# A change to a kernel

A Trainium2 kernel in raw Bass. Each change is traced through the code before it is run; then its result is given, and at the end why.

## The inputs

From the reference program:

~~~python
kernel_name = 'mk_seq_postln_d1_jaxref_r4_38ffe3'
~~~

The reference program's inputs, by name, type and shape:

~~~text
L0_attn_x: float32 [8, 1024, 256]
L0_attn_qkv_w: float32 [768, 256]
L0_attn_proj_w: float32 [256, 256]
L0_attn_proj_b: float32 [256]
L0_attn_curvature: float32 [1, 4, 1, 1]
L0_ffn_scores: float32 [1024, 8]
L0_ffn_expert_weights: float32 [1024, 2]
L0_ffn_expert_indices: int32 [1024, 2]
L0_ffn_w1: float32 [8, 256, 1024]
L0_ffn_w2: float32 [8, 1024, 256]
L0_ffn_bias: float32 [256]
~~~

## The kernel

This version passes the check below. Parts that the changes do not touch are left out, as marked.

~~~python
from contextlib import ExitStack
import numpy as np
import concourse.bass as bass
from concourse import mybir
F32 = mybir.dt.float32
BF16 = mybir.dt.bfloat16
I32 = mybir.dt.int32
ALU = mybir.AluOpType
ACT = mybir.ActivationFunctionType
AX = mybir.AxisListType
P = 128
B, T, C = 8, 1024, 256
H, HD = 16, 16
N_DOT, N_HYP = 6, 4
N_COS = H - N_DOT - N_HYP
HYP0, COS0 = N_DOT, N_DOT + N_HYP
NT = T // P
CK = C // P
HB = 512
GW = P // HD
QPART = (0, 0, 1, 0, 2, 1)
KPART = (0, 1, 0, 2, 0, 1)
NPAIR = len(QPART)
KR = NPAIR * HD
NE, TOPK, FF = 8, 2, 1024
N_TOK = 1024
NROW = N_TOK * TOPK
NTILE = NROW // P + NE - 1
NCOL = NT * TOPK
TINY = 1e-24
HYP_GROUP = tuple(range(HYP0, COS0))
GROUPS = ((12, 13, 14, 15), (10, 11, 4, 5), (0, 1, 2, 3), HYP_GROUP)
PACKED = tuple(h for g in GROUPS for h in g)
VW = 32
class Event:
    def __init__(self, ctx, nc, name, per=1, step=1, carried=False):
        self.sem = ctx.enter_context(nc.semaphore(name))
        self.per, self.step, self.carried = per, step, carried
    def start(self, engine):
        assert self.carried
        engine.sem_inc(self.sem, self.per * self.step)
    def at(self, turn, k=0):
        return turn * (self.per * self.step) + (k + 1 + self.per * self.carried) * self.step
    def before(self, turn, k=0):
        assert self.carried
        return turn * (self.per * self.step) + (k + 1) * self.step
def hold(engine, semaphore, value, passed):
    engine.wait_ge(semaphore, value)
    engine.sem_inc(passed, 1)
def project(nc, io, qk_parts, t_parts, v_rows, route):
    with ExitStack() as ctx:
        def sb(name, shape, dt=F32):
            return ctx.enter_context(nc.sbuf_tensor(name, shape, dt))
        def ev(name, per=1, step=1, carried=False):
            return Event(ctx, nc, name, per, step, carried)
        G = 4
        W_COL = (1, 0, 2, 3)
        SPLIT = (1, 0, 2, 3)
# ... lines 59 to 92 left out
        slot = [ctx.enter_context(nc.psum_tensor(f"p_ps{i}", [P, 2 * HB], F32)) for i in range(4)]
        list_here = ctx.enter_context(nc.semaphore("p_list_here"))
        list_step = ctx.enter_context(nc.semaphore("p_list_step"))
        counted = ctx.enter_context(nc.semaphore("p_counted"))
        zeroed = ctx.enter_context(nc.semaphore("p_zeroed"))
        rows_clear = ctx.enter_context(nc.semaphore("p_rows_clear"))
        consts = ctx.enter_context(nc.semaphore("p_consts"))
        NCONST = 9
        setup_dve = ctx.enter_context(nc.semaphore("p_setup_dve"))
# ... lines 102 to 122 left out
        def _(sp):
# ... lines 124 to 134 left out
            def store_parts(b, k):
                g = SPLIT[k]
                sp.wait_ge(lo_ready.sem, lo_ready.at(b, k))
                half = P if g in (0, 3) else 0
                sp.dma_start(qk_parts[bass.ds(b, 1), g // 2, :, half:half + P, :]
                             .rearrange("o s p t -> p (o s) t"), parts[:, k % 2]) \
                    .then_inc(parts_sent[k % 2].sem, 16)
            def store_rest(b):
                sp.wait_ge(v_copied.sem, v_copied.at(b, 1))
                sp.dma_start(v_rows[bass.ds(b, 1)].rearrange("o p f -> (o p) f"),
                             vt[:].rearrange("p g n h w -> p (g n h w)")).then_inc(v_sent.sem, 16)
                sp.wait_ge(r_step.sem, r_step.at(b, 8))
                sp.dma_start(t_parts[bass.ds(b, 1)].rearrange("o r s t -> (o r) s t"), tp[0:2 * N_HYP]) \
                    .then_inc(tp_sent.sem, 16)
            def load_x(b):
                sp.wait_ge(x_turned.sem, x_turned.before(b, 1))
                sp.dma_start(xin[:], io["x"][bass.ds(b, 1)].rearrange("o (n p) c -> p (o n) c", p=P)) \
                    .then_inc(x_here.sem, 16)
# ... lines 153 to 170 left out
        def _(pe):
# ... lines 172 to 176 left out
            pe.matmul(slot[0][:, 0:P], lists[:, 0, :], mine[:].rearrange("p e n -> p (e n)"), start=True, stop=True)
            pe.matmul(slot[0][:, HB:HB + P], lists[:, 1, :], mine[:].rearrange("p e n -> p (e n)"), start=True, stop=True) \
                .then_inc(counted, 1)
            pe.wait_ge(list_step, 5)
            pe.wait_ge(consts, 16 * NCONST)
            def turn(b, first=False):
# ... lines 183 to 185 left out
                def turn_x(c, ps):
                    for n in range(NT):
                        m = pe.transpose(ps[:, n * P:(n + 1) * P], xin[:, n, c * P:(c + 1) * P], ident[:])
                    m.then_inc(x_turned.sem, 1)
                def product(g, swapped, ps):
                    o = (2 * C if swapped else 0) + W_COL[g] * P
                    for c in range(CK):
                        for t in range(0, T, HB):
                            m = pe.matmul(ps[:, t:t + HB], w[:, c, o:o + P], xT[:, c, t:t + HB],
                                          start=(c == 0), stop=(c == CK - 1))
                    m.then_inc(qk_ready.sem, 1)
                def values(half, ps):
                    for n in range(4):
                        tok = (half * 4 + n) * P
                        for c in range(CK):
                            m = pe.matmul(ps[:, n * C:(n + 1) * C], xT[:, c, tok:tok + P], w[:, c, 4 * C:5 * C],
                                          start=(c == 0), stop=(c == CK - 1))
                    m.then_inc(v_ready.sem, 1)
# ... lines 204 to 216 left out
                def norms(g):
                    for t in range(0, T, HB):
                        m = pe.matmul(slot[1][:, t:t + HB], blk[:], sq[:, g, t:t + HB], start=True, stop=True)
                    m.then_inc(norm_ready.sem, 1)
                norms(0)
# ... lines 222 to 235 left out
                norms(3)
                for t in range(0, T, HB):
                    for g in range(G):
                        m = pe.matmul(slot[0][0:16, t:t + HB], rowind[:, g, :], sq[:, g, t:t + HB],
                                      start=(g == 0), stop=(g == G - 1))
                m.then_inc(rows_ready.sem, 1)
# ... lines 242 to 245 left out
        def _(act):
            act.preload_act_table_set("natural_log_exp_and_others")
            act.wait_ge(consts, 16 * NCONST)
            def roots(d):
                act.wait_ge(ra_ready.sem, ra_ready.at(d))
                act.activation(rr[:], ra[:], ACT.Ln).then_inc(r_ln.sem, 1)
                act.wait_ge(r_ln.sem, r_ln.at(d))
                act.activation(rr[:], rr[:], ACT.Exp, scale=-0.5).then_inc(r_exp.sem, 1)
            def inverse_norms(b, k):
                act.wait_ge(fac_max.sem, fac_max.at(b, k))
                act.activation(fac[:], fac[:], ACT.Ln).then_inc(fac_ln.sem, 1)
                act.wait_ge(fac_ln.sem, fac_ln.at(b, k))
                act.activation(fac[:], fac[:], ACT.Exp, scale=-0.5).then_inc(fac_exp.sem, 1)
            def square(b, g):
                act.wait_ge(rot_ready.sem, rot_ready.at(b, g))
                act.activation(sq[:, g, :], rot[:, g, :], ACT.Square).then_inc(sq_ready.sem, 1)
            def high_and_middle(b, k):
                g, sent = SPLIT[k], parts_sent[k % 2]
                if g in (0, 3):
                    act.wait_ge(scaled.sem, scaled.at(b, g // 3))
                act.wait_ge(sent.sem, sent.before(b, 1) if k < 2 else sent.at(b, 0))
                act.activation(parts[:, k % 2, 0, :], rot[:, g, :], ACT.Copy).then_inc(hi_ready.sem, 1)
                act.wait_ge(rest_ready.sem, rest_ready.at(b, k))
                act.activation(parts[:, k % 2, 1, :], rest[:], ACT.Copy).then_inc(mid_ready.sem, 1)
# ... lines 270 to 292 left out
        def _(dve):
# ... lines 294 to 304 left out
            dve.tensor_copy(cnt[:, 0].rearrange("p e n -> p (e n)"), slot[0][:, 0:P]).then_inc(list_step, 1)
            dve.tensor_copy(cnt[:, 1].rearrange("p e n -> p (e n)"), slot[0][:, HB:HB + P]).then_inc(list_step, 1)
            dve.wait_ge(list_step, 4)
            dve.tensor_tensor_scan(cnt[:, 2].rearrange("p e n -> p (e n)"), lists[:, 3, :],
# ... lines 309 to 350 left out
            def turn(b, first=False):
                def rotate(g):
                    tab = tabs if g < 2 else ktabs[:, g - 2]
                    ps = (slot[1], slot[2], slot[3], slot[0], slot[2], slot[3], slot[0], slot[1])
                    dve.wait_ge(rot_ready.sem, rot_ready.at(b, g - 1) if g else rot_ready.before(b, G - 1))
                    for i in range(2):
                        dve.wait_ge(qk_ready.sem, qk_ready.at(b, 2 * g + i))
# ... lines 358 to 364 left out
                def cut(k):
                    g = SPLIT[k]
                    buf = parts[:, k % 2]
                    dve.wait_ge(hi_ready.sem, hi_ready.at(b, k))
                    dve.tensor_tensor(rest[:], rot[:, g, :], buf[:, 0, :], ALU.subtract).then_inc(rest_ready.sem, 1)
                    dve.wait_ge(mid_ready.sem, mid_ready.at(b, k))
                    dve.tensor_tensor(buf[:, 2, :], rest[:], buf[:, 1, :], ALU.subtract).then_inc(lo_ready.sem, 1)
                    dve.wait_ge(lo_ready.sem, lo_ready.at(b, k))
# ... lines 373 to 398 left out
            def clamp_norms(b, k):
                if k:
                    dve.wait_ge(scaled.sem, scaled.at(b, 0))
                dve.wait_ge(norm_ready.sem, norm_ready.at(b, k))
                dve.tensor_scalar(fac[:], slot[1][:], TINY, nhyp[:, 0:1], ALU.max, ALU.add).then_inc(fac_max.sem, 1)
            def scale(b, k):
                g = 3 * k
                dve.wait_ge(fac_exp.sem, fac_exp.at(b, k))
                dve.wait_ge(sq_ready.sem, sq_ready.at(b, g))
                dve.wait_ge(rot_ready.sem, rot_ready.at(b, g))
                dve.tensor_tensor(rot[:, g, :], rot[:, g, :], fac[:], ALU.mult).then_inc(scaled.sem, 1)
                dve.wait_ge(scaled.sem, scaled.at(b, k))
            def clamp_rows(d):
                dve.wait_ge(rows_ready.sem, rows_ready.at(d))
                dve.tensor_scalar(ra[:], slot[0][0:16, :], radd[:, 0:1], TINY, ALU.add, ALU.max) \
                    .then_inc(ra_ready.sem, 1)
            def step(d, k, ins):
                ins.then_inc(r_step.sem, 1)
                dve.wait_ge(r_step.sem, r_step.at(d, k))
            def inverse_roots(d):
                dve.wait_ge(r_exp.sem, r_exp.at(d))
                step(d, 0, dve.tensor_tensor(rt[:], ra[:], rr[:], ALU.mult))
                step(d, 1, dve.tensor_tensor(rt[:], rt[:], rr[:], ALU.mult))
                step(d, 2, dve.tensor_scalar(rt[:], rt[:], -0.5, 1.5, ALU.mult, ALU.add))
                step(d, 3, dve.tensor_tensor(rr[:], rr[:], rt[:], ALU.mult))
            def cut_roots(d):
                step(d, 4, dve.tensor_tensor(rt[:], ra[:], rr[:], ALU.mult))
                dve.wait_ge(tp_sent.sem, tp_sent.before(d))
                step(d, 5, dve.tensor_copy(tp[:, 0, :], rt[:]))
                step(d, 6, dve.tensor_tensor(ra[:], rt[:], tp[:, 0, :], ALU.subtract))
                step(d, 7, dve.tensor_copy(tp[:, 1, :], ra[:]))
                step(d, 8, dve.tensor_tensor(tp[:, 2, :], ra[:], tp[:, 1, :], ALU.subtract))
# ... lines 431 to 436 left out
def attend(nc, io, qk_parts, t_parts, v_rows, m_parts, x_mid, route):
    with ExitStack() as ctx:
        def sb(name, shape, dt=F32):
            return ctx.enter_context(nc.sbuf_tensor(name, shape, dt))
        def ev(name, per=1, step=1, carried=False):
            return Event(ctx, nc, name, per, step, carried)
        def sem(name):
            return ctx.enter_context(nc.semaphore(name))
        def psum(name):
            return ctx.enter_context(nc.psum_tensor(name, [P, HB], F32))
        NQ, NSLOT = 36, 4
        def quad(u):
            g, v = divmod(u, 12)
            c, j = (0, v) if v < 4 else (1, v - 4)
            t0 = max(HB * c, P * j)
            return g, c, j, t0, HB * (c + 1) - t0
        def pieces(i):
            w = P * (i + 1)
            return [(s0, min(HB, w - s0)) for s0 in range(0, w, HB)]
        def rows_of(h):
            if h < N_DOT:
                return KR + 3
            return KR + NPAIR if h < COS0 else KR
        def scale_of(h):
            return float(HD) ** (-0.5 if h < N_DOT else 0.5)
        NU, QH, GK = 8, 32, 64
        UW = 17 * 2 * GK
        NMIN = 6
        def unit(n):
            e, odd = divmod(n, 2)
            return e, (NT * 2 - 1 - 2 * e - odd, 2 * e + odd)
        def segments(n):
            found, at = [], 0
            for g in unit(n)[1]:
                for half in range(2):
                    w = GK * (g + 1)
                    found.append((g, half, at, [(s0, min(HB, w - s0)) for s0 in range(0, w, HB)]))
                    at += w
            return found
        MIN_COL = {(0, 0): 2, (0, 1): 0, (1, 0): 3, (1, 1): 1, (2, 0): 4, (3, 0): 5}
        def key_blocks(g):
            return [(j, min(P, GK * (g + 1) - P * j)) for j in range(g // 2 + 1)]
        def turns(n, part):
            blocks = key_blocks(unit(n)[1][part])
            return [blocks[q:q + 2] for q in range(0, len(blocks), 2)]
        def home(n, part, j):
            e = unit(n)[0]
            tile = (NT - 1 - e, e)[part]
            if j == tile:
                return NT - 1 + part
            return j + (NT - 1 - e) * part
        HYP_TILES = [t for e in range(NT // 2) for t in (NT - 1 - e, e)]
        work = [[[] for _ in range(NSLOT)] for _ in range(NQ)]
        def spread(u, items):
            for i, item in enumerate(items):
                work[u][i * NSLOT // len(items)].append(item)
        VALUES = 2
        LEAD, SPAN = 12, 122
        wrapped = set()
        def put(at, item):
            if at >= NQ * NSLOT:
                at -= NQ * NSLOT
                wrapped.add(item)
            work[at // NSLOT][at % NSLOT].append(item)
# ... lines 501 to 504 left out
        for n in range(NU):
            ready = LEAD + SPAN * n // (NU - 1)
            args = [("argument", n, k, pc) for k, seg in enumerate(segments(n)) for pc in range(len(seg[3]))]
            span = 2 * len(args) if n else 8
            for a, item in enumerate(args):
                put(ready - span + a * span // len(args), item)
            put(ready, ("square", n))
            put(ready + 4, ("log_square", n))
            put(ready + 6, ("root", n))
            put(ready + 8, ("add_root", n))
            put(ready + 13, ("log_sum", n))
            put(ready + 15, ("log_distance", n))
            put(ready + 17, ("inverse", n))
            put(ready + 19, ("row_bias", n))
            for k in range(4):
                put(ready + 20 + 2 * k, ("hyp_exp", n, k))
            for part, masked, turned in ((0, 23, 28), (1, 28, 33)):
                put(ready + masked, ("mask", n, part))
                for q in range(len(turns(n, part))):
                    put(ready + turned + q, ("turn", n, part, q))
            if n % 2:
                for part in range(2):
                    put(ready + 37 + part, ("hyp_values", HYP_TILES[n - 1 + part]))
        ROUNDS = (((4, 5), 1, 2, 7), ((0, 1, 2, 3), 2, 9, 12))
        MAXIMA = [[(h, i, pc, s0, w) for h in hs for i in range(NT) for pc, (s0, w) in enumerate(pieces(i))]
                  for hs, _, _, _ in ROUNDS]
        for r, (_, _, first_step, steps) in enumerate(ROUNDS):
            for u in range(steps):
                spread(first_step + u, [("maximum", r, m) for m in range(len(MAXIMA[r]))
                                        if m * steps // len(MAXIMA[r]) == u])
            work[first_step + steps][1].append(("join_maxima", r))
            work[first_step + steps][3].append(("turn_maxima", r))
        def columns_of(r):
            hs = ROUNDS[r][0]
            return hs[0] * NT, (hs[-1] + 1) * NT
        SUMS = {0: 119, 1: 123, 2: 143, 5: 150, 6: 154, 7: 158, 3: 178, 4: 181}
        for n, at in SUMS.items():
            put(at, ("turn_sums", n))
        put(41, ("unstage",))
        for k, n in enumerate(SUMS):
            put(38 + 8 * k, ("turn_rows", n))
            put(42 + 8 * k, ("project", n))
            put(46 + 8 * k, ("statistics", 0, n, n + 1))
        for at, item in ((25, ("shift",)), (104, ("variance", 0)), (107, ("inverse_root", 0)), (112, ("newton", 0)),
                         (112, ("normalize", 0)), (116, ("mid_out",)), (121, ("add_bias",)),
                         (122, ("statistics", 1, 0, 2)), (123, ("statistics", 1, 2, 4)), (124, ("statistics", 1, 4, 6)),
                         (125, ("statistics", 1, 6, 8)), (126, ("variance", 1)), (128, ("inverse_root", 1)),
                         (130, ("newton", 1)), (130, ("normalize", 1)), (136, ("rows_out",)), (143, ("rows_in",))):
            put(at, item)
        RINGED = ("argument", "maximum", "turn_maxima", "turn_rows", "project", "turn_sums", "turn", "hyp_values")
        ringed = [item for step in work for slot in step for item in slot if item[0] in RINGED]
        WB = 3
        MORE = -len(ringed) % WB
        n_wide = len(ringed) + MORE
        m_item = ringed.index(("turn_maxima", 1))
        wide = {item: x + MORE * (x > m_item) for x, item in enumerate(ringed)}
        last_argument = [item for item in ringed if item[0] == "argument"][-1]
        LATE = ("turn_rows", "project", "statistics", "variance", "inverse_root", "newton", "normalize", "add_bias", "mid_out",
                "rows_out", "shift")
        def is_late(item):
            return item[0] in LATE or item in wrapped
        tail = [("shift",)] + [item for step in work for slot in step for item in slot if item in wrapped]
        tail += [("turn_rows", 0)]
        for n in range(NT):
            tail += [("turn_rows", n + 1)] * (n + 1 < NT) + [("project", n), ("statistics", 0, n, n + 1)]
        tail += [("variance", 0), ("inverse_root", 0), ("newton", 0), ("normalize", 0), ("mid_out",),
                 ("add_bias",), ("statistics", 1, 0, NT), ("variance", 1), ("inverse_root", 1), ("newton", 1),
                 ("normalize", 1), ("rows_out",)]
        tail_wide = {item: x for x, item in enumerate([it for it in tail if it[0] in RINGED])}
        RB = 3
        def last_turn(n, part=1):
            return "turn", n, part, len(turns(n, part)) - 1
        def ring(b, d, item, index):
            return (b, index[item]) if is_late(item) else (d, wide[item])
        def ring_before(event, b, item):
            return (event.at if is_late(item) else event.before)(b, wide[item])
        def r_before(n):
            if n >= RB:
                return n - RB, False
            return max(m for m in range(NU) if m % RB == n % RB), True
        ident = sb("a_ident", [P, P])
        identb = sb("a_identb", [P, P], BF16)
        masks = sb("a_masks", [P, 2, P])
        masksb = sb("a_masksb", [P, 2, P], BF16)
        hmasks = sb("a_hmasks", [P, 2, 2, GK])
        hmaskb = sb("a_hmaskb", [P, 2, GK], BF16)
        curv = sb("a_curv", [P, 1])
        root = sb("a_root", [P, 5])
        wproj = sb("a_wproj", [P, CK, C])
        bias = sb("a_bias", [P, C])
        bias2 = sb("a_bias2", [P, C])
        Qb = sb("a_Q", [P, H, T], BF16)
        Kb = sb("a_K", [P, H, T], BF16)
        V = sb("a_V", [P, 4, NT, 4, VW])
        PT = sb("a_PT", [P, 2, 4, HB])
        mx = sb("a_mx", [P, 2, N_DOT * NT])
        M_ROWS = 4 * NT
        mneg = sb("a_mneg", [P, N_DOT * NT])
        mpart = sb("a_mpart", [M_ROWS, 2, 3, P], BF16)
        Z = sb("a_Z", [P, 2, UW + NMIN])
        R = sb("a_R", [P, RB, UW + NMIN])
        nb = sb("a_nb", [P, 2, 4])
        PTh = sb("a_PTh", [P, NT + 1, 4, P])
        O = sb("a_O", [P, 4, T])
        early = sb("a_early", [P, HB])
        X = sb("a_X", [P, NT, C])
        Y = sb("a_Y", [P, NT, H, HD])
        rden = sb("a_rden", [P, 2, H])
        YT = sb("a_YT", [P, 2, CK, P])
        st = sb("a_st", [P, NT, 6])
        mv = sb("a_mv", [P, NT, 2])
        rs = sb("a_rs", [P, 3, NT])
        tiny = sb("a_tiny", [P, 1])
        first = sb("a_first", [P, C])
        sB = [ctx.enter_context(nc.psum_tensor(f"a_s{i}", [P, 2, HB], F32)) for i in range(2)]
        oB = psum("a_o")
        wB = [psum(f"a_w{i}") for i in range(WB)]
        consts, setup, act_setup = sem("a_consts"), sem("a_setup"), sem("a_act_setup")
        dve_passed, pool_passed, sp_passed = sem("a_dve_passed"), sem("a_pool_passed"), sem("a_sp_passed")
        pe_passed = sem("a_pe_passed")
        NCONST = 8
        NLOAD = {0: 12, 1: 24, 2: 12, 3: 24}
        qk_here = {g: ev(f"a_qk_here{g}", 1, 16 * NLOAD[g]) for g in range(4)}
        m_sent = ev("a_m_sent", 2, 16)
        m_here = [ev(f"a_m_here{r}", 1, 16 * len(hs)) for r, (hs, _, _, _) in enumerate(ROUNDS)]
        v_here = {g: ev(f"a_v_here{g}", 1, 16) for g in range(4)}
        x_here, x_ready = ev("a_x_here", 1, 16), ev("a_x_ready")
        score = ev("a_score", NQ * 2, carried=True)
        prob = ev("a_prob", NQ * 2, carried=True)
        valued = ev("a_valued", NQ, carried=True)
        o_copied, o_moved = ev("a_o_copied", 6, carried=True), ev("a_o_moved", carried=True)
        wide_full, wide_free = ev("a_wide_full", n_wide, carried=True), ev("a_wide_free", n_wide, carried=True)
        m_step = ev("a_m_step", 10)
        z_sq = ev("a_z_sq", NU)
        z_ln, z_root = ev("a_z_ln", NU), ev("a_z_root", NU)
        z_sum = ev("a_z_sum", NU)
        d_ln, d_ln2 = ev("a_d_ln", NU), ev("a_d_ln2", NU)
        d_inv = ev("a_d_inv", NU, carried=True)
        b_ready = ev("a_b_ready", NU)
        h_prob, h_masked = ev("a_h_prob", 4 * NU), ev("a_h_masked", 2 * NU)
        y_inv, stats = ev("a_y_inv", NT), ev("a_stats", 4 * NT)
        rs_ln, rs_exp = ev("a_rs_ln", 2), ev("a_rs_exp", 2)
        rs_step, normed = ev("a_rs_step", 10), ev("a_normed", 2)
        biased = ev("a_biased")
        mid_sent, out_sent = ev("a_mid_sent", 1, 16), ev("a_out_sent", 1, 16)
        first_here, spread_out = sem("a_first_here"), sem("a_spread_out")
        block = ctx.enter_context(nc.Block())
        @block.sync
        def _(sp):
            for dst, name in ((ident, "ident"), (masks, "masks"), (hmasks, "hmasks"), (curv, "acurv"), (wproj, "w_proj"),
                              (bias, "proj_b"), (bias2, "ffn_b")):
                sp.dma_start(dst[:], io[name]).then_inc(consts, 16)
            sp.dma_start(root[:, 0:1], io["acurv"]).then_inc(consts, 16)
            with nc.Fori(0, B, engines=[sp.engine], hint_back_edge=True) as b:
                def heads(g, runs):
                    for qk, buf, order in ((0, Qb, QPART), (1, Kb, KPART)):
                        for r, part in enumerate(order):
                            for h0, h1 in runs:
                                src = qk_parts[bass.ds(b, 1), qk, part, h0 * HD:h1 * HD, :]
                                sp.dma_start(buf[r * HD:(r + 1) * HD, h0:h1, :],
                                             src.rearrange("o (h d) t -> d (o h) t", d=HD)) \
                                    .then_inc(qk_here[g].sem, 16)
                def values(g):
                    sp.dma_start(V[:, g].rearrange("p n h w -> p (n h w)"),
                                 v_rows[bass.ds(b, 1), :, g * NT * 4 * VW:(g + 1) * NT * 4 * VW]
                                 .rearrange("o p f -> (o p) f")).then_inc(v_here[g].sem, 16)
                sp.wait_ge(valued.sem, valued.before(b, 11))
                heads(0, ((12, 16),))
                values(0)
                hold(sp, valued.sem, valued.before(b, 23), sp_passed)
                heads(1, ((4, 6), (10, 12)))
                values(1)
                hold(sp, wide_full.sem, wide_full.before(b, wide[last_argument]), sp_passed)
                heads(3, ((HYP0, COS0),))
                for i in range(NPAIR):
                    for buf, first, order in ((Qb, 0, QPART), (Kb, N_HYP, KPART)):
                        sp.dma_start(buf[KR + i:KR + i + 1, HYP0:COS0, :],
                                     t_parts[bass.ds(b, 1), first:first + N_HYP, order[i], :]) \
                            .then_inc(qk_here[3].sem, 16)
                hold(sp, valued.sem, valued.before(b, NQ - 1), sp_passed)
                heads(2, ((0, 4),))
                values(2)
                sp.wait_ge(wide_full.sem, ring_before(wide_full, b, ("hyp_values", HYP_TILES[-1])))
                values(3)
                for r, (hs, _, _, _) in enumerate(ROUNDS):
                    c0, c1 = columns_of(r)
                    sp.wait_ge(m_step.sem, m_step.at(b, 5 * r + 4))
                    sp.dma_start(m_parts[c0:c1], mpart[0:c1 - c0, r]).then_inc(m_sent.sem, 16)
                    sp.wait_ge(m_sent.sem, m_sent.at(b, r))
                    for h in hs:
                        sp.dma_start(Qb[KR:KR + 3, h, :].rearrange("r (i c) -> r i c", c=P),
                                     m_parts[h * NT:(h + 1) * NT].rearrange("i r c -> r i c")) \
                            .then_inc(m_here[r].sem, 16)
        @block.tensor
        def _(pe):
            for e in (score, valued, wide_full):
                e.start(pe)
            pe.wait_ge(consts, 16 * NCONST)
            pe.wait_ge(setup, 4)
            def scores(b, u, k):
                g, c, j, t0, w = quad(u)
                x = 2 * u + k
                pe.wait_ge(prob.sem, prob.at(b, x - 2) if x >= 2 else prob.before(b, 2 * NQ - 2 + x))
                diag = t0 == P * j
                for i in range(2):
                    h = GROUPS[g][2 * k + i]
                    r = rows_of(h)
                    m = pe.matmul(sB[x % 2][:, i, 0:w], Kb[0:r, h, P * j:P * j + P], Qb[0:r, h, t0:t0 + w],
                                  start=True, stop=not diag)
                    if diag:
                        m = pe.matmul(sB[x % 2][:, i, 0:P], identb[:], masksb[:, 0, :], start=False, stop=True)
                m.then_inc(score.sem, 1)
            def apply_values(b, u):
                g, c, j, t0, w = quad(u)
                pe.wait_ge(prob.sem, prob.at(b, 2 * u + 1))
                if j == 0:
                    n = 2 * g + c
                    pe.wait_ge(o_copied.sem, o_copied.at(b, n - 1) if n else o_copied.before(b, 5))
                    pe.wait_ge(v_here[g].sem, v_here[g].at(b))
                for k in range(4):
                    m = pe.matmul(oB[VW * k:VW * k + VW, t0 - HB * c:t0 - HB * c + w], V[:, g, j, k, :],
                                  PT[:, u % 2, k, 0:w], start=(j == 0), stop=(j == 4 * c + 3))
                m.then_inc(valued.sem, 1)
            def wide_bank(b, x):
                pe.wait_ge(wide_free.sem, wide_free.at(b, x - WB) if x >= WB else wide_free.before(b, n_wide - WB + x))
                return wB[x % WB]
            def row_maxima(b, x, h, i, s0, w):
                bank = wide_bank(b, x)
                diag = s0 + w == P * (i + 1)
                m = pe.matmul(bank[:, 0:w], Qb[0:KR, h, P * i:P * i + P], Kb[0:KR, h, s0:s0 + w],
                              start=True, stop=not diag)
                if diag:
                    m = pe.matmul(bank[:, w - P:w], identb[:], masksb[:, 1, :], start=False, stop=True)
                m.then_inc(wide_full.sem, 1)
            def arguments(b, n, k, pc):
                g, half, _, pcs = segments(n)[k]
                s0, w = pcs[pc]
                if n == 0 and k == 0 and pc == 0:
                    pe.wait_ge(qk_here[3].sem, qk_here[3].at(b))
                bank, q0 = wide_bank(b, wide["argument", n, k, pc]), GK * g + QH * half
                r = KR + NPAIR
                diag = pc == len(pcs) - 1
                for h in range(N_HYP):
                    m = pe.matmul(bank[QH * h:QH * h + QH, 0:w], Qb[0:r, HYP0 + h, q0:q0 + QH],
                                  Kb[0:r, HYP0 + h, s0:s0 + w], start=True, stop=not diag)
                if diag:
                    m = pe.matmul(bank[:, w - GK:w], identb[:], hmaskb[:, half, :], start=False, stop=True)
                m.then_inc(wide_full.sem, 1)
            def turn_probs(b, d, item, x):
                _, n, part, q = item
                if q == 0:
                    pe.wait_ge(h_masked.sem, h_masked.at(d, 2 * n + part))
                bank = wide_bank(b, x)
                if turns(n, part)[q][0][1] < P:
                    pe.sem_inc(pe_passed, 1)
                for a, (j, w) in enumerate(turns(n, part)[q]):
                    for half in range(2):
                        at = segments(n)[2 * part + half][2] + P * j
                        out = bank[0:w, a * 2 * P:(a + 1) * 2 * P].rearrange("p (h f q) -> p h f q", h=N_HYP, f=2)
                        m = pe.transpose(out[:, :, half, :], R[:, n % RB, at:at + w], ident[:])
                m.then_inc(wide_full.sem, 1)
            def apply_hyp_values(b, d, tile, index):
                e, part = (tile, 1) if tile < NT // 2 else (NT - 1 - tile, 0)
                n = 2 * e + 1
                pe.wait_ge(wide_free.sem, wide_free.at(*ring(b, d, last_turn(n, part), index)))
                bank = wide_bank(b, index["hyp_values", tile])
                if e == 0 and part == 0:
                    pe.wait_ge(v_here[3].sem, v_here[3].at(d))
                for j in range(tile + 1):
                    for k in range(4):
                        m = pe.matmul(bank[VW * k:VW * k + VW, 0:P], V[:, 3, j, k, :], PTh[:, home(n, part, j), k, :],
                                      start=(j == 0), stop=(j == tile))
                m.then_inc(wide_full.sem, 1)
            def turn_sums(b, d, n, index):
                bank = wide_bank(b, index["turn_sums", n])
                pe.wait_ge(o_copied.sem, o_copied.at(d, 4 if n < NT // 2 else 5))
                if n == 0:
                    pe.wait_ge(o_moved.sem, o_moved.at(d))
                pe.wait_ge(wide_free.sem, wide_free.at(*ring(b, d, ("hyp_values", n), index)))
                for g in range(4):
                    m = pe.transpose(bank[:, g * P:(g + 1) * P], O[:, g, n * P:(n + 1) * P], ident[:])
                m.then_inc(wide_full.sem, 1)
            def turn_rows(b, n, x):
                bank = wide_bank(b, x)
                for c in range(CK):
                    m = pe.transpose(bank[:, c * P:(c + 1) * P],
                                     Y[:, n].rearrange("p h d -> p (h d)")[:, c * P:(c + 1) * P], ident[:])
                m.then_inc(wide_full.sem, 1)
            def project_rows(b, n, index):
                x, turned = index["project", n], index["turn_rows", n]
                if turned > x - WB:
                    pe.wait_ge(wide_free.sem, wide_free.at(b, turned))
                    bank = wB[x % WB]
                else:
                    bank = wide_bank(b, x)
                for c in range(CK):
                    m = pe.matmul(bank[:, 0:C], YT[:, n % 2, c, :], wproj[:, c, :], start=(c == 0), stop=(c == CK - 1))
                m.then_inc(wide_full.sem, 1)
            def do(b, d, item, index):
                kind = item[0]
                if kind == "values":
                    apply_values(d, item[1])
                elif kind == "argument":
                    arguments(b, *item[1:])
                elif kind == "maximum":
                    h, i, pc, s0, w = MAXIMA[item[1]][item[2]]
                    if item[2] == 0:
                        g = ROUNDS[item[1]][1]
                        pe.wait_ge(qk_here[g].sem, qk_here[g].at(b))
                    row_maxima(b, wide[item], h, i, s0, w)
                elif kind == "turn_maxima":
                    bank = wide_bank(b, wide[item])
                    r = item[1]
                    c0, c1 = columns_of(r)
                    pe.wait_ge(m_step.sem, m_step.at(b, 5 * r))
                    pe.transpose(bank[0:c1 - c0, 0:P], mneg[:, c0:c1], ident[:]).then_inc(wide_full.sem, 1 + MORE * r)
                elif kind == "turn":
                    turn_probs(b, d, item, index[item])
                elif kind == "hyp_values":
                    apply_hyp_values(b, d, item[1], index)
                elif kind == "turn_sums":
                    turn_sums(b, d, item[1], index)
                elif kind == "turn_rows":
                    turn_rows(b, item[1], index[item])
                elif kind == "project":
                    project_rows(b, item[1], index)
            def turn(b, first=False):
                for u, step in enumerate(work):
                    for k, slot in enumerate(step):
                        if k == 0 and u == 0:
                            pe.wait_ge(qk_here[0].sem, qk_here[0].at(b))
                        if k == 0 and u in (12, 24):
                            here = m_here[u // 24]
                            pe.wait_ge(here.sem, here.at(b))
                        if k % 2 == 0:
                            scores(b, u, k // 2)
                        for item in slot:
                            if not is_late(item):
                                do(b, b, item, wide)
                            elif not first:
                                do(b, b - 1, item, wide)
                            elif item[0] in RINGED:
                                wide_bank(b, wide[item])
                                pe.wait_ge(wide_full.sem, wide_full.at(b, wide[item] - 1) if wide[item] else
                                           wide_full.before(b, n_wide - 1))
                                pe.sem_inc(wide_full.sem, 1)
            turn(0, first=True)
            with nc.Fori(1, B, engines=[pe.engine], hint_back_edge=True) as b:
                turn(b)
            for item in tail:
                do(B, B - 1, item, tail_wide)
        @block.scalar
        def _(act):
            act.preload_act_table_set("natural_log_exp_and_others")
            prob.start(act)
            d_inv.start(act)
            act.wait_ge(consts, 16 * NCONST)
            act.activation(root[:, 4:5], curv[:], ACT.Ln).then_inc(act_setup, 1)
            act.wait_ge(act_setup, 1)
            act.activation(root[:, 0:1], root[:, 4:5], ACT.Exp, scale=0.5).then_inc(act_setup, 1)
            act.wait_ge(setup, 8)
            def exponentials(b, u, k):
                g, c, j, t0, w = quad(u)
                x = 2 * u + k
                act.wait_ge(valued.sem, valued.at(b, u - 2) if u >= 2 else valued.before(b, NQ - 2 + u))
                act.wait_ge(score.sem, score.at(b, x))
                act.activation(PT[:, u % 2, 2 * k:2 * k + 2, 0:w], sB[x % 2][:, :, 0:w], ACT.Exp,
                               scale=scale_of(GROUPS[g][2 * k])).then_inc(prob.sem, 1)
            def do(d, item):
                kind, n = item[0], item[1] if len(item) > 1 else None
                if kind in ("log_square", "root", "log_sum", "log_distance", "inverse", "hyp_exp"):
                    z, r = Z[:, n % 2, :], R[:, n % RB, :]
                if kind == "log_square":
                    act.wait_ge(z_sq.sem, z_sq.at(d, n))
                    act.activation(r, r, ACT.Ln, bias=-1.0).then_inc(z_ln.sem, 1)
                elif kind == "root":
                    act.wait_ge(z_ln.sem, z_ln.at(d, n))
                    act.activation(r, r, ACT.Exp, scale=0.5).then_inc(z_root.sem, 1)
                elif kind == "log_sum":
                    act.wait_ge(z_sum.sem, z_sum.at(d, n))
                    act.activation(r, z, ACT.Ln).then_inc(d_ln.sem, 1)
                elif kind == "log_distance":
                    act.wait_ge(d_ln.sem, d_ln.at(d, n))
                    act.activation(z, r, ACT.Ln, bias=root[:, 3:4]).then_inc(d_ln2.sem, 1)
                elif kind == "inverse":
                    act.wait_ge(d_ln2.sem, d_ln2.at(d, n))
                    act.activation(r, z, ACT.Exp, scale=-1.0, bias=root[:, 2:3]).then_inc(d_inv.sem, 1)
                elif kind == "hyp_exp":
                    k = item[2]
                    if k == 0:
                        act.wait_ge(b_ready.sem, b_ready.at(d, n))
                    g, _, at, _ = segments(n)[k]
                    act.activation(R[:, n % RB, at:at + GK * (g + 1)], R[:, n % RB, at:at + GK * (g + 1)], ACT.Exp,
                                   bias=nb[:, n % 2, k:k + 1]).then_inc(h_prob.sem, 1)
                elif kind == "inverse_root":
                    inverse_root(d, item[1])
            def inverse_root(d, a):
                act.wait_ge(stats.sem, stats.at(d, 2 * NT * (a + 1) - 1))
                act.activation(rs[:, 1], mv[:, :, 1], ACT.Ln, bias=tiny[:]).then_inc(rs_ln.sem, 1)
                act.wait_ge(rs_ln.sem, rs_ln.at(d, a))
                act.activation(rs[:, 1], rs[:, 1], ACT.Exp, scale=-0.5).then_inc(rs_exp.sem, 1)
            def turn(b, first=False):
                for u, step in enumerate(work):
                    for k, slot in enumerate(step):
                        if k % 2 == 0:
                            exponentials(b, u, k // 2)
                        for item in slot:
                            if not is_late(item):
                                do(b, item)
                            elif not first:
                                do(b - 1, item)
# ... lines 916 to 921 left out
        def _(pool):
            def rows_out(d, dram, normal, sent):
                hold(pool, normed.sem, normed.at(d, normal), pool_passed)
                pool.dma_start(dram[bass.ds(d, 1)].rearrange("o (n p) c -> p (o n) c", p=P), X[:]).then_inc(sent.sem, 16)
            def rows_in(b):
                pool.dma_start(X[:], io["x"][bass.ds(b, 1)].rearrange("o (n p) c -> p (o n) c", p=P)) \
                    .then_inc(x_here.sem, 16)
            def do(b, d, item):
                kind, n = item[0], item[1] if len(item) > 1 else None
                if kind in ("square", "add_root"):
                    z, r = Z[:, n % 2, :], R[:, n % RB, :]
                if kind == "square":
                    pool.wait_ge(wide_free.sem, wide_free.at(b, wide["argument", n, 3, 0]))
                    m, earlier = r_before(n)
                    pool.wait_ge(wide_full.sem, ring_before(wide_full, b, last_turn(m)) if earlier else
                                 wide_full.at(b, wide[last_turn(m)]))
                    pool.tensor_tensor(r, z, z, ALU.mult).then_inc(z_sq.sem, 1)
# ... lines 939 to 948 left out
                elif kind == "unstage":
                    pool.wait_ge(o_copied.sem, o_copied.at(d, 0))
                    hold(pool, wide_full.sem, wide_full.at(b, wide["turn_sums", NT // 2 - 1]), pool_passed)
                    pool.tensor_copy(O[:, 0, 0:HB], early[:]).then_inc(o_moved.sem, 1)
                elif kind == "newton":
                    def step(k, ins):
                        ins.then_inc(rs_step.sem, 1)
                        hold(pool, rs_step.sem, rs_step.at(d, 5 * n + k), pool_passed)
# ... lines 957 to 975 left out
            def load_rows(n):
                if n:
                    pool.wait_ge(spread_out, 16 * TOPK * n)
                pool.dma_start(first[:], x_mid[0, n * P:(n + 1) * P, :]).then_inc(first_here, 16)
            def spread_rows(n):
                pool.wait_ge(first_here, 16 * (n + 1))
                for k in range(n * TOPK, (n + 1) * TOPK):
                    pool.indirect_dma_start(route["xs"], bass.IndirectOffsetOnAxis(route["pos"][:, k:k + 1], 0),
                                            first[:], None).then_inc(spread_out, 16)
# ... lines 985 to 1012 left out
        def _(dve):
            for e in (wide_free, o_copied):
                e.start(dve)
            dve.memset(Kb[KR:KR + 3, 0:N_DOT, :], 1.0).then_inc(setup, 1)
            dve.memset(tiny[:], 1e-5)
            dve.memset(mx[:], -3.0e38).then_inc(setup, 1)
# ... lines 1019 to 1034 left out
            def clamp(b, n, k, pc):
                _, _, at, pcs = segments(n)[k]
                s0, w = pcs[pc]
                x = wide["argument", n, k, pc]
                if k == 0 and pc == 0:
                    dve.wait_ge(d_inv.sem, d_inv.at(b, n - 2) if n >= 2 else d_inv.before(b, NU - 2 + n))
                dve.wait_ge(wide_full.sem, wide_full.at(b, x))
                low = UW + MIN_COL[k, pc]
                dve.tensor_scalar(Z[:, n % 2, at + s0:at + s0 + w], wB[x % WB][:, 0:w],
                                  float(np.float32(1.0 + 1e-7)), 3.0e38, ALU.max, ALU.min,
                                  accum_out=Z[:, n % 2, low:low + 1]).then_inc(wide_free.sem, 1)
            def row_maximum(b, r, m):
                h, i, pc, s0, w = MAXIMA[r][m]
                x, col = wide["maximum", r, m], h * NT + i
                dve.wait_ge(wide_full.sem, wide_full.at(b, x))
                dve.tensor_reduce(mx[:, pc, col:col + 1], wB[x % WB][:, 0:w], AX.X, ALU.max).then_inc(wide_free.sem, 1)
            def join_maxima(b, r):
                c0, c1 = columns_of(r)
                dve.wait_ge(wide_free.sem, wide_free.at(b, wide["maximum", r, len(MAXIMA[r]) - 1]))
                dve.tensor_reduce(mneg[:, c0:c1], mx[:, :, c0:c1].rearrange("p k c -> p c k"), AX.X, ALU.max, negate=True) \
                    .then_inc(m_step.sem, 1)
# ... lines 1056 to 1069 left out
            def row_bias(d, n):
                r = R[:, n % RB, :]
                dve.wait_ge(d_inv.sem, d_inv.at(d, n))
                dve.tensor_reduce(nb[:, n % 2, 0:2], r[:, UW:UW + 4].rearrange("p (c s) -> p s c", s=2), AX.X, ALU.max, negate=True)
                dve.tensor_reduce(nb[:, n % 2, 2:4], r[:, UW + 4:UW + 6].unsqueeze(2), AX.X, ALU.max, negate=True) \
                    .then_inc(b_ready.sem, 1)
            def copy_turned(b, d, item, index):
# ... lines 1077 to 1080 left out
                if n % 2 == 0 and part == 0 and q == 0:
                    used = "hyp_values", HYP_TILES[n - 1]
                    dve.wait_ge(wide_full.sem, wide_full.at(*ring(b, d, used, index)) if e else
                                ring_before(wide_full, b, used))
                dve.wait_ge(wide_full.sem, wide_full.at(b, x))
# ... lines 1086 to 1096 left out
            def copy_hyp_sums(b, tile, x):
                dve.wait_ge(wide_full.sem, wide_full.at(b, x))
                dve.tensor_copy(O[:, 3, P * tile:P * tile + P], wB[x % WB][:, 0:P]).then_inc(wide_free.sem, 1)
            def copy_sums(b, m):
                g, c = divmod(m, 2)
                dve.wait_ge(valued.sem, valued.at(b, 12 * g + (3 if c == 0 else 11)))
                if m == 0:
                    dve.wait_ge(o_moved.sem, o_moved.before(b))
                    dve.tensor_copy(early[:], oB[:]).then_inc(o_copied.sem, 1)
                else:
                    dve.tensor_copy(O[:, g, HB * c:HB * c + HB], oB[:]).then_inc(o_copied.sem, 1)
            def divide_sums(b, d, n, x):
                sums = wB[x % WB][:].rearrange("p (h w) -> p h w", w=VW)
                dve.wait_ge(wide_full.sem, wide_full.at(b, x))
                dve.reciprocal(rden[:, n % 2, :], sums[:, :, HD]).then_inc(y_inv.sem, 1)
                dve.wait_ge(y_inv.sem, y_inv.at(d, list(SUMS).index(n)))
                dve.tensor_tensor(Y[:, n], sums[:, :, 0:HD],
                                  rden[:, n % 2, :].unsqueeze(2).to_broadcast([P, H, HD]), ALU.mult) \
                    .then_inc(wide_free.sem, 1)
            def copy_rows(b, d, n, x):
                dve.wait_ge(wide_full.sem, wide_full.at(b, x))
                dve.tensor_copy(YT[:, n % 2].rearrange("p c t -> p (c t)"), wB[x % WB][:, 0:C]).then_inc(wide_free.sem, 1)
            def residual(b, d, n, x):
                if n == 0:
                    dve.wait_ge(x_ready.sem, x_ready.at(d))
                dve.wait_ge(wide_full.sem, wide_full.at(b, x))
                dve.tensor_tensor(X[:, n, :], X[:, n, :], wB[x % WB][:, 0:C], ALU.add).then_inc(wide_free.sem, 1)
            def do(b, d, item, index):
# ... lines 1125 to 1132 left out
                elif kind == "statistics":
                    _, a, n0, n1 = item
                    if a == 0:
                        dve.wait_ge(wide_free.sem, wide_free.at(b, index["project", n1 - 1]))
                    else:
                        dve.wait_ge(biased.sem, biased.at(d))
                    for n in range(n0, n1):
# ... lines 1140 to 1165 left out
            def turn(b, first=False):
                for step in work:
                    for slot in step:
                        for item in slot:
# ... lines 1170 to 1173 left out
                            elif item[0] in RINGED:
                                dve.wait_ge(wide_full.sem, wide_full.at(b, wide[item]))
                                dve.wait_ge(wide_free.sem, wide_free.at(b, wide[item] - 1) if wide[item] else
                                            wide_free.before(b, n_wide - 1))
                                dve.sem_inc(wide_free.sem, 1)
# ... lines 1179 to 1183 left out
def experts(nc, io, x_mid, route):
    with ExitStack() as ctx:
        def sb(name, shape, dt=F32):
            return ctx.enter_context(nc.sbuf_tensor(name, shape, dt))
        def sem(name):
            return ctx.enter_context(nc.semaphore(name))
        NF = FF // P
        NW = 6
        ROWS = ((0, 2), (2, 8), (8, NTILE))
        HALVES = 2
# ... lines 1194 to 1208 left out
        xb = [ctx.enter_context(nc.psum_tensor(f"e_xb{i}", [P, HB], F32)) for i in range(2)]
        hid = [ctx.enter_context(nc.psum_tensor(f"e_h{i}", [P, HB], F32)) for i in range(4)]
        yp = [ctx.enter_context(nc.psum_tensor(f"e_y{i}", [P, HB], F32)) for i in range(2)]
# ... lines 1212 to 1223 left out
        def _(sp):
            def load(t):
                if t >= NW:
                    sp.wait_ge(mixed, t - NW + 1)
                e = sp.value_load(route["own"][0:1, t:t + 1], min_val=0, max_val=NE - 1)
                sp.dma_start(w12[:, t % NW].rearrange("p k f -> p (k f)"),
                             io["w12"][bass.ds(e, 1)].rearrange("o p f -> (o p) f")).then_inc(w_here[t % NW], 16)
            def load_rows(k):
                t0, t1 = ROWS[k]
                sp.dma_start(rows[:, t0:t1, :], xs[t0 * P:t1 * P, :].rearrange("(n p) c -> p n c", p=P)) \
                    .then_inc(rows_here[k], 16)
            sp.dma_start(ident[:], io["ident"]).then_inc(consts, 16)
# ... lines 1236 to 1259 left out
        def _(pe):
            pe.wait_ge(consts, 16)
            def turn_rows(t):
                pe.wait_ge(rows_here[next(k for k, (t0, t1) in enumerate(ROWS) if t < t1)], 16)
                if t >= 2:
                    pe.wait_ge(xt_ready, t - 1)
                for c in range(CK):
                    m = pe.transpose(xb[t % 2][:, c * P:(c + 1) * P], rows[:, t, c * P:(c + 1) * P], ident[:])
                m.then_inc(turned, 1)
# ... lines 1269 to 1281 left out
            def second(t):
                pe.wait_ge(gelu, 2 * t + 2)
                if t >= 2:
                    pe.wait_ge(copied, t - 1)
                for f in range(NF):
                    m = pe.matmul(yp[t % 2][:, 0:C], hT[:, t % 2, f, :], w12[:, t % NW, 1, f * C:(f + 1) * C],
                                  start=(f == 0), stop=(f == NF - 1))
                m.then_inc(mixed, 1)
# ... lines 1290 to 1315 left out
        def _(pool):
            for i in range(2):
                pool.wait_ge(y_sent[i], 16 * ((NTILE + 1 - i) // 2))
            for k in range(NCOL):
                pool.indirect_dma_start(back[:, k, :], None, ys,
                                        bass.IndirectOffsetOnAxis(route["pos"][:, k:k + 1], 0)).then_inc(back_here[k], 16)
        @block.vector
        def _(dve):
            def copy_xt(t):
                dve.wait_ge(turned, t + 1)
                if t >= 2:
                    dve.wait_ge(hidden, 2 * (t - 2) + 2)
                dve.tensor_copy(xT[:, t % 2].rearrange("p c t -> p (c t)"), xb[t % 2][:, 0:C]).then_inc(xt_ready, 1)
            def copy_y(t):
                dve.wait_ge(mixed, t + 1)
                if t >= 2:
                    dve.wait_ge(y_sent[t % 2], 16 * (t // 2))
                dve.tensor_copy(yrow[:, t % 2, :], yp[t % 2][:, 0:C]).then_inc(copied, 1)
# ... lines 1334 to 1363 left out
                def step(k, ins):
                    ins.then_inc(ln_chain, 1)
                    dve.wait_ge(ln_chain, 4 * a + k)
# ... lines 1367 to 1378 left out
def shape_constants():
# ... lines 1380 to 1385 left out
    for g, first in enumerate((GW, 0, 0, GW)):
        for j in range(GW):
            h = first + j
            row = None
            if HYP0 <= h < COS0:
                row = h - HYP0 + (N_HYP if g >= 2 else 0)
            elif h >= COS0 and g >= 2:
                row = 2 * N_HYP + h - COS0
# ... lines 1394 to 1455 left out
def build(nc, io):
    def scratch(name, shape, dt=F32):
        return nc.dram_tensor(name, shape, dt, kind="Internal").ap()
# ... lines 1459 to 1463 left out
    with ExitStack() as ctx:
        route = {"xs": scratch("xs", [NTILE * P, C]), "ys": scratch("ys", [NTILE * P, C]),
                 "pos": ctx.enter_context(nc.sbuf_tensor("r_pos", [P, NCOL], I32)),
                 "own": ctx.enter_context(nc.sbuf_tensor("r_own", [P, NTILE], I32))}
# ... lines 1468 to 1470 left out
def kernel(**inputs):
    import concourse.bacc as bacc
    from concourse.bass_utils import run_bass_kernel_spmd
    nc = bacc.Bacc("TRN2", target_bir_lowering=False, num_devices=1)
    arrays = {f"in_{n}": np.asarray(a) for n, a in {**shape_constants(), **lay_out(**inputs)}.items()}
    io = {n[3:]: nc.dram_tensor(n, a.shape, mybir.dt.from_np(a.dtype), kind="ExternalInput").ap()
          for n, a in arrays.items()}
    io["out"] = nc.dram_tensor("out", (B, T, C), F32, kind="ExternalOutput").ap()
    build(nc, io)
    return run_bass_kernel_spmd(nc, [arrays], core_ids=[0]).results[0]["out"]
~~~

## The check

Each version is built for the chip and then run in the instruction-level simulator with its race detector on. The run must end, and the outputs must be finite and agree with the reference within bounds. A version can fail by a data race, a semaphore race, a deadlock, NaN or inf, wrong values, a read of memory that it has not written, or a refusal by the build. The simulator fills memory that was never written with NaN and refuses most reads of bytes that still belong to an earlier tile. The race detector takes semaphore waits and drains, with what follows from them, as order. Queue order serves between TensorE's matmuls and transposes, except in the row-tile case below; on another engine it does not order a compute instruction's write after an earlier compute instruction's read, whatever the distance. It also counts as data races, when nothing orders them, two engines on one PSUM bank and 32-partition quadrant, reads included; two matmuls from different row tiles of one tiling mode into one bank and quadrant; and two Pool instructions in which different Q7 cores both read or both write the same 16 partitions, the cores being counted from each operand's start partition. A wait on an engine's compute instruction covers its earlier compute instructions. Most reads of SBUF or PSUM bytes last written under another tensor's name are refused, padding included.

## Change 1, to the kernel above

~~~diff
--- before.py
+++ after.py
@@ -704,6 +704,12 @@
             def scores(b, u, k):
                 g, c, j, t0, w = quad(u)
                 x = 2 * u + k
+                if w <= HB // 2:
+                    free = HB - w - P
+                    for _ in range(8 * P // free):
+                        h = GROUPS[g][2 * k]
+                        pe.matmul(sB[x % 2][:, 0, w + P:HB], Kb[0:KR, h, P * j:P * j + P], Qb[0:KR, h, 0:free],
+                                  start=True, stop=True)
                 pe.wait_ge(prob.sem, prob.at(b, x - 2) if x >= 2 else prob.before(b, 2 * NQ - 2 + x))
                 diag = t0 == P * j
                 for i in range(2):
~~~

### Trace

1. The single hunk, in `scores(b, u, k)` on TensorE. For `w <= 256` it adds `8 * P // free` matmuls with `free = HB - w - P`. They write `sB[x % 2][:, 0, w + P:HB]` and read `Kb[0:KR, h, ...]` and `Qb[0:KR, h, 0:free]`. They sit before `pe.wait_ge(prob.sem, ...)`. No semaphore, tile or bank is added.

2. Trips. `quad(u)` with v = 0..3 gives w = 512, 384, 256, 128. With v = 4..11 it gives 512 for j 0..4, then 384, 256, 128. The branch runs at v = 2, 3, 10, 11. For w = 256, free = 128, there are 8 matmuls and the output is columns 384:512. For w = 128, free = 256, there are 4 matmuls and the output is columns 256:512. Output width equals moving width in both cases. Neither slice is empty nor passes the 512 columns of the bank.

3. Operand legality. Both SBUF operands are BF16 with 96 partitions (KR = 6·16) from partition 0, stationary 128 columns. The output is fp32 in PSUM on 128 partitions within one bank. These are legal for TensorE.

4. Are the operands written? Groups 0, 1 and 2 supply h = 12, 14, 10, 4, 0, 2. In step u = 2, h = 12 and 14 come from `heads(0, ((12, 16),))`, and PE passed `qk_here[0]` at u = 0. For groups 1 and 2 the branch starts at u = 14 and 26, after the ordinary scores of u = 12 and 24 and their `m_here` waits. SP issues those stores to `m_parts` after its head loads, while the `maximum` items wait on `qk_here[1]` and `qk_here[2]` themselves. Columns 0:free of `Qb` and rows 0:96 are filled by the same loads. Rows KR and up, which the maxima DMAs write, are not read. This closes.

5. Are the operands reloaded too soon? SP reloads group 0 after `valued.before(b, 11)`. The values matmul of u = 11 follows the scores of u = 11 through `prob.at(b, 2 * u + 1)`, so the new reads precede it in TensorE's queue. The later groups follow the same pattern with 23 and 35. This closes.

6. Does the junk reach a result? The real matmul that follows writes 0:w with `start=True`, and the diagonal mask adds to columns 0:P that it has just set. The exponential reads 0:w only. The next wider quad begins with `start=True` over its own width. The values are untouched.

7. Does the new write meet an earlier reader? `sB[x % 2]` was last used at x - 2, that is u - 1 with the same k. There w was 384 before 256, and 256 before 128. ACT reads `sB[x % 2][:, :, 0:w]`, columns 0:384 or 0:256, and then increments `prob`. The added writes begin exactly at column 384 or 256, so no bytes overlap.

8. The bank does overlap. `sB` is `[P, 2, HB]` fp32, so index 0 is one 2 KiB bank over 128 partitions. The PSUM page of the Trainium skill says that TensorE writing and ScalarE reading one bank and quadrant together collide even at disjoint columns. The check counts this as a race too.

9. Does another wait order it? Take u = 2, k = 0, x = 4. The reader is exponential 2. The previous scores, x = 3, waited for `prob.at(b, 1)` only. The required `prob.at(b, 2)` now stands after the added matmuls. `score` runs from PE to ACT and gives no order back. `wide_free` is raised by DVE, which learns of ACT's exponentials only through `valued`.

10. One cover remains possible: `apply_values(b, u - 1)` waits for `prob.at(b, 2u - 1)`. If it stood before the scores of step u, it would cover both x - 2 = 2u - 2 and 2u - 1. The placement of the `values` items is in left-out lines. The printed evidence points to a later slot: `apply_values(d, ...)` takes the late turn `d`, so a values item is expected to wrap past the last step. `PT` has two slots, freed by `valued.at(b, u - 2)`, which leaves room for that delay. With values(u - 1) issued after the step u scores, the newest known count is below what is required, and nothing orders the pair.

11. Other neighbours: the matmuls of `wB` and `oB` use other banks, and all the score matmuls occupy the full row tile (96 rows or more). There is no row-tile pair. No count changes, so there is no deadlock or semaphore race.

12. Weighing: operands, values and counts close. The open place is the write into bank 0 of `sB[x % 2]` while ACT may still be reading that bank for x - 2, first at u = 2 of the first turn. The forecast is a data race by PSUM bank conflict, with the unseen placement of `values` as the one reservation.

Verdict before the run: it fails with a data race (chance of passing: 8 in 100).

### Result

The version failed with a data race.

~~~text
PsumBankConflict: PSUM bank conflict (core 0): PE WRITE(a_s0) and the earlier Activation READ(a_s0) both use PSUM bank 0, partitions 0-31, and nothing orders them: the earlier instruction is Activation instruction #165 and engine PE is only synchronized with Activation instructions through #164.
Prior Instruction I-5144 : ACT Activation wait:S[a_score]>=75 out=[dt.float32@a_PT_set+2048:[[4096, 128], [512, 2], [1, 384]]] in=[dt.float32@a_s0_set:[[1024, 128], [512, 2], [1, 384]], 0, 4, 0] func=ActivationFunctionType.Exp  update:S[a_prob]++1
Current Instruction I-1260 :  PE Matmult out=[dt.float32@a_s0_set+384:[[1024, 128], [1, 128]]] in=[dt.bfloat16@a_Q_set+12288:[[16384, 96], [1, 128]], dt.bfloat16@a_K_set+12544:[[16384, 96], [1, 128]]] start_tensor_calc=True stop_tensor_calc=True tile_size=(128, 128) tile_position=(0, 0) 
~~~

## Trying a fix

Steps 8, 9 and 12 found it. Activation #165 is exponential 2 (a_score>=75, columns 0:384 of a_s0); the PE write at a_s0+384 belongs to x = 4, with PE synchronized only through #164. The repair must put `prob.at(b, x - 2)` before the added writes.

~~~diff
--- before.py
+++ after.py
@@ -705,4 +705,5 @@
                 g, c, j, t0, w = quad(u)
                 x = 2 * u + k
+                pe.wait_ge(prob.sem, prob.at(b, x - 2) if x >= 2 else prob.before(b, 2 * NQ - 2 + x))
                 if w <= HB // 2:
                     free = HB - w - P
@@ -711,5 +712,4 @@
                         pe.matmul(sB[x % 2][:, 0, w + P:HB], Kb[0:KR, h, P * j:P * j + P], Qb[0:KR, h, 0:free],
                                   start=True, stop=True)
-                pe.wait_ge(prob.sem, prob.at(b, x - 2) if x >= 2 else prob.before(b, 2 * NQ - 2 + x))
                 diag = t0 == P * j
                 for i in range(2):
~~~

The existing wait now covers the last exponential that read `sB[x % 2]`, and the next one waits for a `score` raised after the real matmuls, so no reader shares the bank with the added writes. The matmuls keep their number, operands and columns, and no count or space changes. The real products still start afresh over 0:w. The remaining risk is an operand reload that the first fault hid, but the head loads wait for later values matmuls, so it is small. Chance of passing: 95 in 100.

The patched version passed the check.

The run confirms that `prob.at(b, x - 2)`, placed ahead of the added matmuls, orders them after the last exponential that read the tile, and that no further fault of the check was hidden; the patched version was not run on a chip. The patch cures the fault with a wait that the real matmuls already needed. It gives up issuing the added matmuls before that wait, where they could overlap the exponential.

## Why change 1 failed

PSUM is guarded by bank and 32-partition quadrant, not by address: this is the check's rule and that of the PSUM page of the Trainium skill. Before the change, `pe.wait_ge(prob.sem, ...)` stood ahead of every write to `sB[x % 2]` in `scores`.

A chip would be exposed too: by that page, accesses that overlap in time raise `PSUM_COLLISION` and can corrupt the read. Whether these two overlap in time on a chip was not run.

The trace in hindsight. Step 9 decided it and named the exact pair; step 8 gave the bank rule.
Step 9 is false in one phrase: DVE "learns of ACT's exponentials only through `valued`". In `clamp` and `row_bias` DVE also waits on `d_inv.sem`, which ACT raises after earlier exponentials in its queue. At the reported place this gave no cover.
Step 10 rested on left-out lines for the placement of `values`. The failing run settles that nothing ahead of the reported matmul, a values wait included, covered that read. The patched version no longer depends on that placement for the order of the added writes.

To carry over. When TensorE work is added ahead of the wait that frees a PSUM tile, check its bank and quadrant against the previous reader on another engine, because disjoint columns of one bank and quadrant still conflict.
